# A change to a kernel

A Trainium2 kernel in raw Bass. Each change is traced through the code before it is run; then its result is given, and at the end why.

## The inputs

From the reference program:

~~~python
kernel_name = 'mk_adj_preln_d2_adj_r2_3a23d5'
_drawn_inputs = setup_inputs
def setup_inputs(seed: int=0):
    np.random.seed(seed)
    _w = jnp.asarray
    def _rec_inputs():
        import jax
        import jax.numpy as jnp
        _gk = jax.random.key(seed)
        x = -0.000929 + 1 * jax.random.normal(jax.random.fold_in(_gk, 1), (4096, 128), jnp.float32)
        _a = jax.random.bernoulli(jax.random.fold_in(_gk, 2), 0.00390625, (4096, 4096))
        _a = jnp.logical_or(_a, jnp.eye(4096, dtype=bool))
        _af = _a.astype(jnp.float32)
        adj = _af
        return (x, adj)
    x, adj = _rec_inputs()
    def _L0_gnn_setup():
        import jax, jax.numpy as jnp
        import numpy as np
        N, DIN, DOUT = (4096, 128, 128)
        NEG = -9000000000000000.0
        ALPHA = 0.2
        key = jax.random.key(seed)
        kx, ka, kw, ks, kr = jax.random.split(key, 5)
        X = jax.random.normal(kx, (N, DIN), dtype=jnp.float32)
        A = (jax.random.uniform(ka, (N, N)) < 0.01).astype(jnp.float32)
        A = A.at[jnp.arange(N), jnp.arange(N)].set(1.0)
        lim_w = float(np.sqrt(6.0 / (DIN + DOUT)))
        W = jax.random.uniform(kw, (DOUT, DIN), jnp.float32, -lim_w, lim_w)
        b = jnp.zeros((DOUT,), jnp.float32)
        lim_a = float(np.sqrt(6.0 / (DOUT + 1)))
        a_s = jax.random.uniform(ks, (DOUT, 1), jnp.float32, -lim_a, lim_a)
        a_r = jax.random.uniform(kr, (DOUT, 1), jnp.float32, -lim_a, lim_a)
        return {'X': X, 'A': A, 'W': W, 'b': b, 'a_s': a_s, 'a_r': a_r}
    _L0_gnn_all = _L0_gnn_setup()
    _L0_gnn_in = {k: v for k, v in _L0_gnn_all.items() if k in ('W', 'b', 'a_s', 'a_r')}
    del _L0_gnn_all
    def _L1_gnn_setup():
        import jax, jax.numpy as jnp
        import numpy as np
        N, D = (4096, 128)
        EDGE_PROB = 0.005
        COS_EPS = 1e-08
        key = jax.random.key(seed)
        kx, ka = jax.random.split(key)
        x = jax.random.normal(kx, (N, D), dtype=jnp.float32)
        adj = (jax.random.uniform(ka, (N, N)) < EDGE_PROB).astype(jnp.float32)
        return {'t': jnp.float32(0.0), 'x': x, 'adj': adj, 'alpha': jnp.float32(0.5), 'beta': jnp.float32(1.0)}
    _L1_gnn_all = _L1_gnn_setup()
    _L1_gnn_in = {k: v for k, v in _L1_gnn_all.items() if k in ('t', 'alpha', 'beta')}
    del _L1_gnn_all
    return {'x': x, 'adj': adj, 'L0_gnn_W': _L0_gnn_in['W'], 'L0_gnn_b': _L0_gnn_in['b'], 'L0_gnn_a_s': _L0_gnn_in['a_s'], 'L0_gnn_a_r': _L0_gnn_in['a_r'], 'L1_gnn_t': _L1_gnn_in['t'], 'L1_gnn_alpha': _L1_gnn_in['alpha'], 'L1_gnn_beta': _L1_gnn_in['beta']}
def setup_inputs(seed=0):
    import zlib
    import numpy as np
    out = dict(_drawn_inputs(seed))
    spreads = {'L0_gnn_b': (0.0, 0.1)}
    factors = {}
    for name, (base, spread) in spreads.items():
        noise = np.random.default_rng([zlib.crc32(name.encode()), seed]).standard_normal(out[name].shape)
        drawn = base * np.exp(spread * noise) if base else spread * noise
        out[name] = jnp.asarray(drawn.astype(out[name].dtype))
    for name, factor in factors.items():
        out[name] = (out[name] * factor).astype(out[name].dtype)
    return out
~~~

## The kernel

This version passes the check below. Parts that the changes do not touch are left out, as marked.

~~~python
from contextlib import ExitStack
import concourse.bass as bass
from concourse import mybir
ALU = mybir.AluOpType
ACT = mybir.ActivationFunctionType
F32 = mybir.dt.float32
F16 = mybir.dt.float16
BF16 = mybir.dt.bfloat16
U8 = mybir.dt.uint8
U16 = mybir.dt.uint16
F8 = mybir.dt.float8e5
AX = mybir.AxisListType
P = 128
SLOPE = 0.2
# ... lines 15 to 18 left out
H_SCALE = 64.0
EDGE = 1.0
EDGE_F8 = 2.0 ** -16
Y_SCALE = 64.0
# ... lines 23 to 30 left out
def gat_then_cosine_diffusion(nc, x, adjT, WT, params, out):
    N, D = x.shape
    T = N // P
    CW = 1024
    C = N // CW
    R = CW // P
    HW = CW // 2
    RH = R // 2
    A = D + 1
    BK = 3
    NT = C * T
    LOADS = 6
# ... lines 43 to 48 left out
    BANKS = [(k, min(BK, R - BK * k)) for k in range((R + BK - 1) // BK)]
    def wait(engine, semaphore, value):
        if not (isinstance(value, int) and value <= 0):
            engine.wait_ge(semaphore, value)
    with ExitStack() as ctx:
        def sb(name, shape, dt=F32):
            return ctx.enter_context(nc.sbuf_tensor(name, shape, dt))
        def sem(name):
            return ctx.enter_context(nc.semaphore(name))
        adj8 = sb("adj8", [P, NT, CW], U8)
        stage = sb("stage", [P, 4, CW])
        cbuf = sb("cbuf", [P, T * A])
        gbuf = sb("gbuf", [P, T, 2 * A], F16)
        res = sb("res", [P, T, D])
        wt = sb("wt", [P, 2, CW])
        degs = sb("degs", [P, 2, HW], U16)
        degb = sb("degb", [P, CW], BF16)
        ident = sb("ident", [P, P])
        ones = sb("ones", [P, P])
# ... lines 68 to 73 left out
        rstd = sb("rstd", [P, T])
        dis = sb("dis", [P, T])
# ... lines 76 to 80 left out
        vj = sb("vj", [P, T])
        gj = sb("gj", [P, T])
        rden = sb("rden", [P, R])
        sc = sb("sc", [P, 16])
        (C_RMAX, C_RTOP, C_M8R, C_M2R, C_PBS, C_BAS, C_EMA, C_SIG, C_MSIG,
         C_BSC, C_NB, C_E0, C_AS, C_T, C_BND, C_TAU) = range(16)
        def col(k):
            return sc[:, k:k + 1]
# ... lines 89 to 94 left out
        SHIFT = 16
        cb = cbuf[:, SHIFT:SHIFT + N]
        h1 = cbuf[:, SHIFT:SHIFT + N].rearrange("p (t d) -> p t d", d=D)
        hp = cbuf[:, :].bitcast(F16)[:, 0:T * (2 * D + 1)].rearrange("p (t a) -> p t a", a=2 * D + 1)
        late = flat(adj8[:, NT - T:NT, :]).bitcast(F32)
        h0T = late[:, 0:T * D]
        h0 = late[:, T * D:2 * T * D].rearrange("p (t d) -> p t d", d=D)
        wt3 = stage[:, 3, :]
        wk = flat(adj8[:, NT - T - 4:NT - T, :]).bitcast(F32)
# ... lines 104 to 109 stand in the diff
        w_sb, as_sb, bc_sb = wk[:, 0:P], wk[:, P:2 * P], wk[:, 2 * P:3 * P]
        ar_as = wk[:, 3 * P:3 * P + 2]
        alpha, beta = wk[:, 3 * P + 2:3 * P + 3], wk[:, 3 * P + 3:3 * P + 4]
        brow = wk[:, 3 * P + 4:4 * P + 5]
        wtr = wk[:, 4 * P + 8:4 * P + 8 + A]
        ws_sb = wk[:, 6 * P:7 * P]
        adj_words = flat(adj8[:, :, :]).bitcast(I32).rearrange("p (n i) -> p n i", i=CW // 4)
# ... lines 117 to 119 left out
        fin = flat(stage[:, 2:4, :])[:, 0:R * A].rearrange("p (r a) -> p r a", a=A)
        hnT = flat(gbuf[:, :, :])[:, 0:2 * N].rearrange("p (k i) -> p k i", k=2)
        hn = flat(degs[:, :, :]).bitcast(F16).rearrange("p (k t d) -> p k t d", k=2, d=D)
        tot = degb[:, :].bitcast(F32)[:, 0:A]
        hparts = wt[:, 1, :].bitcast(F16).rearrange("p (k t d) -> p k t d", k=2, d=D)
        ps = ctx.enter_context(nc.psum_tensor("ps", [P, 8, 512], F32))
        def area(k):
            return flat(ps[:, 2 * k:2 * k + 2, :])
        def first_bank(c):
            return BK * (c % 2)
        def acc(fb, r, width):
            b, o = bank(r)
            return ps[:, fb + b, o:o + width]
        cbp = area(3)
        D_BANKS = ((0, 1), (2, 6))
        def deg_cols(fb):
            return ps[:, fb + 2, 260:260 + R]
        def accs(fb, k, n):
# ... lines 138 to 143 stand in the diff
        x_loaded = [sem(f"x_loaded{q}") for q in range(C)]
        w_loaded = sem("w_loaded")
        adj_loaded = [sem(f"adj_loaded{s}") for s in range(LOADS)]
        c_placed = sem("c_placed")
        consts_ready = sem("consts_ready")
# ... lines 149 to 152 left out
        wprod_kept = sem("wprod_kept")
        abs_ready = sem("abs_ready")
        l1_psum = sem("l1_psum")
        g_scaled = sem("g_scaled")
        g_step = sem("g_step")
        nmr_ready = sem("nmr_ready")
        h0_ready = [sem(f"h0_ready{q}") for q in range(C)]
        h0T_psum = sem("h0T_psum")
# ... lines 161 to 166 stand in the diff
        rmax_one = sem("rmax_one")
        rmax_all = sem("rmax_all")
        shift_ready = sem("shift_ready")
        vg_ready = sem("vg_ready")
        first_c = sem("first_c")
        c_step = sem("c_step")
        scal_ready = sem("scal_ready")
        g_ready = sem("g_ready")
        c_ready = sem("c_ready")
# ... lines 176 to 206 left out
        at = adjT.rearrange("(t p) (c i) -> c t p i", p=P, i=CW)
        POW_LN0 = [q + 1 for q in range(C)]
        def POW_DIS(c):
            return C + 2 * c + 1
        def POW_LN1(c):
            return C + 2 * c + 2
        POW_NORM = (3 * C + 1, 3 * C + 2)
# ... lines 214 to 220 stand in the diff
        block = ctx.enter_context(nc.Block())
        @block.sync
        def _(sp):
            sp.dma_start(par_sb, params).then_inc(w_loaded, 16)
            sp.dma_start(wtr[:, 0:D], WT).then_inc(w_loaded, 16)
            for q in range(C):
                sp.dma_start(res[:, q * R:(q + 1) * R, :], xt[:, q * R:(q + 1) * R, :]).then_inc(x_loaded[q], 16)
            for sub in range(2 * C):
                sp.wait_ge(hn_split, sub + 1)
                for k in range(2):
                    sp.dma_start_transpose(
                        hnT[:, k, sub * HW:(sub + 1) * HW].rearrange("p (t i) -> p t i", i=P),
                        hn[:, k, :, :].rearrange("p t d -> p (t d)")).then_inc(hnT_turned, 16)
            pieces = [(c * R, (c + 1) * R) for c in range(C - 1)] + [(T - R, T - RH), (T - RH, T)]
            for k, (t0, t1) in enumerate(pieces):
                sp.wait_ge(out_ready, k + 1)
                sp.dma_start(ot[:, t0:t1, :], res[:, t0:t1, :]).then_inc(stored, 16)
            sp.wait_ge(stored, 16 * len(pieces))
        @block.gpsimd
        def _(pool):
            pool.memset(ident[:, :], 0.0).then_inc(consts_ready, 1)
            pool.memset(half[:, :], -0.5).then_inc(consts_ready, 1)
            pool.memset(ones[:, :], 1.0).then_inc(consts_ready, 1)
# ... lines 244 to 247 left out
            pool.affine_select(out=ident[:, :], in_=ident[:, :], compare_op=ALU.not_equal, fill=1.0, base=0,
                               pattern=[[-1, P]], channel_multiplier=1).then_inc(consts_ready, 1)
            def power(answer, dst, src, w):
                pool.wait_ge(pow_asked, answer)
                nc.gpsimd.tensor_tensor(dst[:, w], pow_in[:, src, w], half[:, w], ALU.pow).then_inc(pow_done, 1)
            def load(m):
                if m >= LOADS:
                    pool.wait_ge(adj_loaded[m % LOADS], 16 * (m // LOADS))
                c, t = m // TP, 2 * (m % TP)
# ... lines 257 to 269 stand in the diff
                pool.wait_ge(g_step, 2 * part + 1)
                nc.gpsimd.tensor_copy(high, product).then_inc(g_step, 1)
                pool.wait_ge(g_step, 2 * part + 2)
                nc.gpsimd.tensor_tensor(gbuf[:, t0:t1, A:A + D], product, high, ALU.subtract).then_inc(g_ready, 1)
            def count_edges(c, k):
                m = c * TP + k
                wait_loaded(pool, m)
                if k == 1:
                    wait(pool, degb_ready, c)
# ... lines 279 to 282 left out
                nc.gpsimd.tensor_tensor(degw, before, adj_words[:, 2 * m:2 * m + 2, :], ALU.add).then_inc(count_step, 1)
            for c in range(C):
                for k in range(TP):
                    m = c * TP + k
                    if m + LOADS < NT // 2:
                        if m + LOADS == (NT - T - 25) // 2:
                            pool.wait_ge(s_psum, C)
# ... lines 290 to 298 stand in the diff
                        power(POW_DIS(c - 1), dis, 1, chunk_cols[c - 1])
                    if c >= 1 and k == 5:
                        power(POW_LN1(c - 1), rstd, 0, chunk_cols[c - 1])
            power(POW_DIS(C - 1), dis, 1, chunk_cols[C - 1])
            power(POW_LN1(C - 1), rstd, 0, chunk_cols[C - 1])
            power(POW_NORM[0], invn, 2, slice(0, T - R))
            power(POW_NORM[1], invn, 2, chunk_cols[C - 1])
        @block.scalar
        def _(act):
            def normalize(dst, t):
                return nc.scalar.activation(dst, res[:, t, :], ACT.Relu, bias=nmr[:, t:t + 1], scale=rstd[:, t:t + 1])
            act.wait_ge(w_loaded, 16 * 2)
            nc.scalar.activation(abs_w, wtr[:, 0:D], ACT.Abs).then_inc(abs_ready, 1)
            act.wait_ge(wprod_ready, 1)
            nc.scalar.activation(wtr[:, D:A], ps[:, 7, 128:129], ACT.Copy).then_inc(wprod_kept, 1)
            nc.scalar.activation(brow[:, D:A], ps[:, 7, 130:131], ACT.Copy).then_inc(wprod_kept, 1)
            nc.scalar.activation(col(C_BAS), ps[:, 7, 131:132], ACT.Copy).then_inc(wprod_kept, 1)
            nc.scalar.activation(ws_sb, ps[:, 7, 0:P], ACT.Copy).then_inc(wprod_kept, 1)
            nc.scalar.activation(col(C_EMA), alpha, ACT.Exp, scale=-1.0).then_inc(scal_ready, 1)
            def norm0(q):
                act.wait_ge(nmr_ready, q + 1)
                for t in range(q * R, (q + 1) * R):
# ... lines 321 to 338 stand in the diff
                nc.scalar.activation(c_full(q), c_full(q), ACT.Exp, scale=-1.0).then_inc(c_step, 1)
                act.wait_ge(c_step, 3 * q - 1)
# ... lines 341 to 357 stand in the diff
            for f, w in enumerate(halves_of):
# ... lines 359 to 367 stand in the diff
                    ins = normalize(h1[:, c * R + r, :], c * R + r)
                if R - 1 in rows:
                    ins.then_inc(h1_ready, 1)
            def dis_h(q, rows=range(R)):
                act.wait_ge(pow_done, POW_DIS(q))
                for r in rows:
                    t = q * R + r
                    ins = nc.scalar.activation(dh[:, t, 0, :], h1[:, t, :], ACT.Copy, scale=dis[:, t:t + 1])
                if R - 1 in rows:
                    ins.then_inc(dh_hi, 1)
            def squares(q):
# ... lines 379 to 381 left out
                squared = flat(ps[:, 1:3, :]) if q < C - 1 else area(2)
                for t in range(R):
                    ins = nc.scalar.activation(squared[:, t * D:(t + 1) * D], h1[:, q * R + t, :], ACT.Square,
                                               accum_out=ssq[:, q * R + t:q * R + t + 1])
                ins.then_inc(ssq_ready, 1)
            for c in range(C - 1):
                place_c(c + 1)
# ... lines 389 to 395 stand in the diff
                squares(q)
            def make_hn(c, hf):
                wait(act, hnT_turned, 32 * (2 * c + hf))
                for t in range(RH):
                    tile = c * R + hf * RH + t
                    ins = nc.scalar.activation(hn[:, 0, t, :], row(h1, tile), ACT.Copy, scale=invn[:, tile:tile + 1])
                ins.then_inc(hn_ready, 1)
            def high_hp(c):
                wait(act, hp_ready, c)
                nc.scalar.activation(hparts[:, 0, :, :], h1[:, bass.ds(c * R, R), :], ACT.Copy,
                                     scale=H_SCALE).then_inc(hp_hi, 1)
# ... lines 407 to 424 left out
            def expo(n, par):
                act.wait_ge(z_ready, n + 1)
                nc.scalar.activation(area(par), area(par), ACT.Exp, bias=col(C_NB),
                                     scale=col(C_BSC)).then_inc(q_ready, 1)
            def y_high(n, par):
                act.wait_ge(y_ready, n + 1)
                wait(act, y_used, n - 1)
                nc.scalar.activation(yp[:, par, 0, :], wt[:, par, :], ACT.Copy,
                                     scale=Y_SCALE).then_inc(yhi_ready, 1)
# ... lines 434 to 438 left out
            def keep_sums(c):
                wait(act, out_ready, c)
                for k, n in BANKS:
                    if k < len(BANKS) - 1:
                        act.wait_ge(sums_ready, c * (len(BANKS) - 1) + k + 1)
                    else:
                        act.wait_ge(y_used, (c + 1) * T)
                    nc.scalar.activation(fin[:, k * BK:k * BK + n, :], accs(4, k, n), ACT.Copy).then_inc(sums_kept, 1)
# ... lines 447 to 462 left out
        def _(pe):
            pe.wait_ge(w_loaded, 16 * 2)
            pe.matmul(ps[:, 7, 0:P], w_sb, as_sb, start=True, stop=True)
            pe.matmul(ps[:, 7, 128:129], w_sb, ar_as[:, 0:1], start=True, stop=True)
            pe.matmul(ps[:, 7, 130:132], bc_sb, ar_as, start=True, stop=True).then_inc(wprod_ready, 1)
            pe.wait_ge(consts_ready, 7)
            pe.wait_ge(abs_ready, 1)
            pe.matmul(ps[:, 6, 0:D], ones[:, :], abs_w, start=True, stop=True).then_inc(l1_psum, 1)
            def keep_clock(n, b):
                for _ in range(n):
# ... lines 473 to 519 stand in the diff
                    n = c * T + t
                    pe.wait_ge(p_ready, 2 * k0 + n + 1)
                    low, high = (halves(weights(n))[:, k, :] for k in range(HALVES))
                    G = row(gbuf, 2 * k0 + t)
                    for r in range(R):
                        w = slice(r * P, (r + 1) * P)
                        pe.matmul(acc(fb, r, A), high[:, w], G[:, 0:A],
                                  start=t == 0 and isinstance(k0, int) and r % BK == 0, stop=False,
                                  skip_group_check=True)
                        pe.matmul(acc(fb, r, A), high[:, w], G[:, A:2 * A], start=False, stop=False,
                                  skip_group_check=True)
                        mm = pe.matmul(acc(fb, r, A), low[:, w], G[:, 0:A], start=False, stop=False,
                                       skip_group_check=True)
                    mm.then_inc(p_used, 1)
# ... lines 534 to 536 left out
            def degrees(c):
                pe.wait_ge(degb_ready, c + 1)
                for r in range(R):
                    mm = pe.matmul(deg_cols(first_bank(c))[:, r:r + 1], degb[:, r * P:(r + 1) * P], onesb[:, 0:1],
                                   start=r == 0, stop=r == R - 1, skip_group_check=True)
                mm.then_inc(deg_psum, 1)
# ... lines 543 to 549 stand in the diff
                        attend(0, k)
                    for q in range(2, C):
                        pe.wait_ge(g_ready, q + 1)
                        attend_three(0, 4 + 3 * (q - 2))
                        pe.wait_ge(c_step, 3 * q - 5)
                        scores(q)
                    pe.wait_ge(g_ready, len(G_PARTS))
# ... lines 557 to 573 left out
            def diffuse(c, hf, t):
                if t % R == 0:
                    pe.wait_ge(dh_lo, t // R + 1)
                edges = adj8[:, c * T + t, hf * HW:(hf + 1) * HW].bitcast(F8)
                for r in range(RH):
                    mm = pe.matmul(ps[:, D_BANKS[hf][r // 2], (r % 2) * 2 * D:(r % 2 + 1) * 2 * D],
                                   edges[:, r * P:(r + 1) * P], dh[:, t, :, :].rearrange("p k d -> p (k d)"),
                                   start=t == 0 and r % 2 == 0, stop=t == T - 1, skip_group_check=True)
                if t == T - 1:
                    mm.then_inc(d_psum[hf], 1)
# ... lines 584 to 595 left out
            def cosine(c, t, n, par):
                wait(pe, y_ready, n - 1)
                if isinstance(n, int) and n < 2:
                    pe.wait_ge(d_free[par], C)
                for a, b in ((0, 0), (0, 1), (1, 0)):
                    for f in range(CW // 512):
                        mm = pe.matmul(ps[:, 2 * par + f, :], hnT[:, a, bass.ds(t * P, P)],
                                       hnT[:, b, bass.ds(c * CW + f * 512, 512)],
                                       start=(a, b) == (0, 0), stop=a == 1, skip_group_check=True)
                mm.then_inc(z_ready, 1)
            def weigh(t, n, par, c=None):
                first, last = c is not None and t == 0, c is not None and t == T - 1
                pe.wait_ge(ylo_ready, n + 1)
                for r in range(R):
                    if first and r % BK == 0:
                        wait(pe, sums_kept, ((c - 1) * len(BANKS) + r // BK + 1) if c >= 1 else 0)
                    hi, lo = (yp[:, par, k, r * P:(r + 1) * P] for k in range(2))
                    pe.matmul(acc(4, r, A), hi, hp[:, t, 0:A], start=first and r % BK == 0, stop=False,
                              skip_group_check=True)
                    pe.matmul(acc(4, r, D), hi, hp[:, t, A:A + D], start=False, stop=False, skip_group_check=True)
                    mm = pe.matmul(acc(4, r, A), lo, hp[:, t, 0:A], start=False, stop=False, skip_group_check=True)
                    if last and r % BK == BK - 1:
                        mm.then_inc(sums_ready, 1)
                mm.then_inc(y_used, 1)
            def sum_h1(tiles):
                for t in tiles:
                    pe.matmul(ps[:, 7, 0:A], ones16[:, :], hp[:, t, 0:A], start=(t == 0), stop=False,
                              skip_group_check=True)
                    mm = pe.matmul(ps[:, 7, 0:D], ones16[:, :], hp[:, t, A:A + D], start=False, stop=(t == T - 1),
                                   skip_group_check=True)
                if T - 1 in tiles:
                    mm.then_inc(tot_psum, 1)
# ... lines 628 to 635 left out
            for c in range(C):
# ... lines 637 to 644 left out
                for t in range(T - 4, T):
# ... lines 646 to 648 left out
                    elif c + 1 < C:
# ... lines 650 to 652 left out
        def _(dve):
            class Chain:
                def __init__(self, semaphore, base=0):
                    self.semaphore, self.base, self.k = semaphore, base, 0
                def link(self, ins):
                    self.k += 1
                    ins.then_inc(self.semaphore, 1)
                    dve.wait_ge(self.semaphore, self.base + self.k)
            pro = Chain(dve_step)
            def row_stats(c, rows):
                for t in rows:
                    ins = nc.vector.bn_stats(bst[:, t, :], res[:, c * R + t, :])
                pro.link(ins)
            def ask_rstd(c, m=0):
                for t in range(R):
                    ins = nc.vector.bn_aggr(mv[:, m, t, :], bst[:, t, :])
                pro.link(ins)
                nc.vector.tensor_scalar(pow_in[:, 0, c * R:(c + 1) * R], mv[:, m, :, 1], LN_EPS, None,
                                        ALU.add).then_inc(pow_asked, 1)
# ... lines 672 to 674 left out
            def mean_shift(c, answer, m=0):
                dve.wait_ge(pow_done, answer)
                w = slice(c * R, (c + 1) * R)
                nc.vector.scalar_tensor_tensor(out=nmr[:, w], in0=mv[:, m, :, 0], scalar=-1.0, in1=rstd[:, w],
                                               op0=ALU.mult, op1=ALU.mult).then_inc(nmr_ready, 1)
            def center(q, m):
                w = slice(q * R, (q + 1) * R)
                pro.link(nc.vector.tensor_tensor(h0[:, w, :], res[:, w, :],
                                                 mv[:, m, :, 0:1].broadcast_to([P, R, D]), ALU.subtract))
            def norm0(q):
                dve.wait_ge(pow_done, POW_LN0[q])
                w = slice(q * R, (q + 1) * R)
                nc.vector.scalar_tensor_tensor(
                    out=h0[:, w, :], in0=h0[:, w, :], scalar=0.0, in1=rstd[:, w].unsqueeze(2).broadcast_to([P, R, D]),
# ... lines 689 to 699 stand in the diff
            dve.wait_ge(l1_psum, 1)
            pro.link(nc.vector.scalar_tensor_tensor(out=bound, in0=ps[:, 6, 0:D], scalar=H_MAX, in1=abs_b,
                                                    op0=ALU.mult, op1=ALU.add))
            pro.link(nc.vector.tensor_reduce(col(C_BND), bound, AX.X, ALU.max))
            pro.link(nc.vector.tensor_scalar(col(C_BND), col(C_BND), TINY, None, ALU.max))
            nc.vector.reciprocal(col(C_TAU), col(C_BND))
            dve.wait_ge(x_loaded[0], 16)
            statistics(0, 0)
            dve.wait_ge(x_loaded[1], 16)
            statistics(1, 1)
            mean_shift(0, POW_LN0[0], 0)
            dve.wait_ge(x_loaded[2], 16)
            statistics(2, 0)
            mean_shift(1, POW_LN0[1], 1)
            dve.wait_ge(x_loaded[3], 16)
            statistics(3, 1)
            center(2, 0)
            norm0(2)
# ... lines 718 to 724 stand in the diff
            nc.vector.tensor_scalar(col(C_MSIG), col(C_SIG), -1.0, -1.0, ALU.mult, ALU.add)
# ... lines 726 to 754 stand in the diff
                pro.link(nc.vector.scalar_tensor_tensor(out=gbuf[:, :, A + D], in0=gj[:, :], scalar=G_SCALE,
                                                        in1=gbuf[:, :, D], op0=ALU.mult, op1=ALU.subtract))
                nc.vector.tensor_scalar(gj[:, :], gj[:, :], col(C_TAU), G_SCALE, ALU.mult,
                                        ALU.mult).then_inc(g_scaled, 1)
            def pack_v():
                dve.wait_ge(vg_ready, 1)
                pro.link(nc.vector.tensor_scalar(halves(disd[:, :])[:, 1, :], vj[:, :], P_SCALE * BELOW, None, ALU.mult))
                pro.link(nc.vector.scalar_tensor_tensor(out=halves(disd[:, :])[:, 0, :], in0=vj[:, :], scalar=P_SCALE,
                                                        in1=halves(disd[:, :])[:, 1, :], op0=ALU.mult,
                                                        op1=ALU.subtract))
            def first_low_c():
                for f in range(2):
                    w = slice(f * HW, (f + 1) * HW)
                    dve.wait_ge(first_c, f + 5)
# ... lines 769 to 775 stand in the diff
                nc.vector.scalar_tensor_tensor(out=words[:, 0, :], in0=c_full(q), scalar=P_SCALE, in1=words[:, 1, :],
                                               op0=ALU.mult, op1=ALU.subtract).then_inc(c_ready, 1)
            def edge_weights(c, t):
                n = c * T + t
                wait_loaded(dve, n // 2)
                wait(dve, p_used, n + 1 - BUFFERS)
                nc.vector.scalar_tensor_tensor(out=weights(n), in0=cbp,
                                               scalar=disd[:, t:t + 1], in1=adj8[:, n, :],
                                               op0=ALU.max, op1=ALU.mult).then_inc(p_ready, 1)
            def sum_counts(c):
                dve.wait_ge(count_step, (c + 1) * (TP - 1))
                wait(dve, deg_psum, c)
                even, odd = (degs[:, k, :].bitcast(U8) for k in range(2))
                nc.vector.tensor_tensor(degb[:, :], even, odd, ALU.add).then_inc(degb_ready, 1)
# ... lines 790 to 795 left out
            def ask_dis(c):
                dve.wait_ge(deg_psum, c + 1)
                nc.vector.tensor_scalar(pow_in[:, 1, c * R:(c + 1) * R], deg_cols(first_bank(c)), EDGE,
                                        1.0 / (EDGE * DH_SCALE ** 2), ALU.max, ALU.mult).then_inc(pow_asked, 1)
            def invert_den(c):
                dve.wait_ge(p_used, (c + 1) * T)
                dve.wait_ge(deg_psum, c + 1)
                for k, n in BANKS:
                    ins = nc.vector.reciprocal(rden[:, k * BK:k * BK + n], accs(first_bank(c), k, n)[:, :, D])
                pro.link(ins)
                pro.link(nc.vector.tensor_scalar(rden[:, :], rden[:, :], col(C_BND), None, ALU.mult))
            def add_attention(c, rows):
                fb = first_bank(c)
                for r in rows:
                    dst = res[:, c * R + r, :]
                    ins = nc.vector.scalar_tensor_tensor(out=dst, in0=acc(fb, r, D), scalar=rden[:, r:r + 1], in1=dst,
                                                         op0=ALU.mult, op1=ALU.add)
                if R - 1 in rows:
                    ins.then_inc(acc_free, 1)
            def dis_h_low(q, rows=range(R)):
                dve.wait_ge(dh_hi, q + 1)
                for t in rows:
                    t += q * R
                    ins = nc.vector.scalar_tensor_tensor(out=dh[:, t, 1, :], in0=h1[:, t, :], scalar=dis[:, t:t + 1],
                                                         in1=dh[:, t, 0, :], op0=ALU.mult, op1=ALU.subtract)
                if R - 1 in rows:
                    ins.then_inc(dh_lo, 1)
            low, high = range(R // 2), range(R // 2, R)
# ... lines 824 to 831 stand in the diff
            low_c(1)
            edge_pairs(0, 10, 13)
            low_c(2)
# ... lines 835 to 841 stand in the diff
                invert_den(c - 1)
                add_attention(c - 1, low)
                edge_pair(c, 3)
                add_attention(c - 1, high)
                ask_dis(c - 1)
# ... lines 847 to 863 left out
            def take_diffusion(chain, c, hf, part):
                dve.wait_ge(d_psum[hf], c + 1)
                for r in range(RH):
                    tile = c * R + hf * RH + r
                    o = (r % 2) * 2 * D + part * D
                    ins = nc.vector.scalar_tensor_tensor(
                        out=row(res, tile), in0=ps[:, D_BANKS[hf][r // 2], o:o + D], scalar=disd[:, bass.ds(tile, 1)],
                        in1=row(res, tile), op0=ALU.mult, op1=ALU.add)
                if part:
                    chain.link(ins)
                else:
                    ins.then_inc(d_free[hf], 1)
            def split_hn(c, hf):
                dve.wait_ge(hn_ready, 2 * c + hf + 1)
                for t in range(RH):
                    tile = c * R + hf * RH + t
                    ins = nc.vector.scalar_tensor_tensor(out=hn[:, 1, t, :], in0=row(h1, tile),
                                                         scalar=invn[:, bass.ds(tile, 1)], in1=hn[:, 0, t, :],
                                                         op0=ALU.mult, op1=ALU.subtract)
                ins.then_inc(hn_split, 1)
            def drop_h1(chain, c):
                w = bass.ds(c * R, R)
                chain.link(nc.vector.scalar_tensor_tensor(out=res[:, w, :], in0=h1[:, w, :], scalar=col(C_MSIG),
                                                          in1=res[:, w, :], op0=ALU.mult, op1=ALU.add))
# ... lines 888 to 892 left out
            def place_hp(c):
# ... lines 894 to 896 left out
                nc.vector.tensor_copy(hp[:, w, A:A + D], hparts[:, 1, :, :]).then_inc(hp_ready, 1)
# ... lines 898 to 906 left out
            def ask_norms(which, w):
                dve.wait_ge(ssq_ready, C - 1 + which)
                nc.vector.tensor_scalar(pow_in[:, 2, w], ssq[:, w], COS_EPS ** 2, 1.0 / HN_SCALE ** 2,
                                        ALU.max, ALU.mult).then_inc(pow_asked, 1)
# ... lines 911 to 938 left out
            def mask(n, par):
                dve.wait_ge(q_ready, n + 1)
                wait(dve, ylo_ready, n - 1)
                nc.vector.scalar_tensor_tensor(out=wt[:, par, :], in0=area(par), scalar=col(C_E0),
                                               in1=adj8[:, n, :], op0=ALU.subtract, op1=ALU.mult).then_inc(y_ready, 1)
            def y_low(n, par):
                dve.wait_ge(yhi_ready, n + 1)
                nc.vector.scalar_tensor_tensor(out=yp[:, par, 1, :], in0=wt[:, par, :], scalar=Y_SCALE,
                                               in1=yp[:, par, 0, :], op0=ALU.mult,
                                               op1=ALU.subtract).then_inc(ylo_ready, 1)
            def take_sums(c):
                dve.wait_ge(out_ready, c)
                for k, n in BANKS:
                    if k < len(BANKS) - 1:
                        dve.wait_ge(sums_ready, c * (len(BANKS) - 1) + k + 1)
                    else:
                        dve.wait_ge(y_used, (c + 1) * T)
                    ins = nc.vector.tensor_tensor(fin[:, k * BK:k * BK + n, :], accs(4, k, n),
                                                  tot[:, :].unsqueeze(1).broadcast_to([P, n, A]), ALU.add)
                pro.link(ins)
            def add_tot(c, rows):
                dve.wait_ge(sums_kept, (c + 1) * len(BANKS))
# ... lines 961 to 966 left out
            def finish(c, rows):
                for r in rows:
                    dst = res[:, c * R + r, :]
                    ins = nc.vector.scalar_tensor_tensor(out=dst, in0=fin[:, r, 0:D], scalar=rden[:, r:r + 1],
                                                         in1=dst, op0=ALU.mult, op1=ALU.add)
                if R - 1 in rows or c == C - 1:
                    ins.then_inc(out_ready, 1)
# ... lines 974 to 1034 left out
~~~

## The check

Each version is built for the chip and then run in the instruction-level simulator with its race detector on. The run must end, and the outputs must be finite and agree with the reference within bounds. A version can fail by a data race, a semaphore race, a deadlock, NaN or inf, wrong values, a read of memory that it has not written, or a refusal by the build. The simulator fills memory that was never written with NaN and refuses most reads of bytes that still belong to an earlier tile.

## Change 1, to the kernel above

~~~diff
--- before.py
+++ after.py
@@ -104,6 +104,7 @@
         wk2 = flat(adj8[:, NT - T - 8:NT - T - 4, :]).bitcast(F32)
         abs_w, bound, abs_b = (wk2[:, k * P:(k + 1) * P] for k in range(3))
         H32 = flat(adj8[:, NT - T - 25:NT - T - 8, :]).bitcast(F32)[:, 0:T * A].rearrange("p (t a) -> p t a", a=A)
+        ranks = dis
         def c_full(q):
             return stage[:, q % (C - 1), :]
         par_sb = wk[:, 0:4 * P + 4]
@@ -138,6 +139,7 @@
             return ps[:, fb + k, 0:n * A].rearrange("p (r a) -> p r a", a=A)
         BUFFERS = 3
         EARLY = 4
+        FINISH = (6, 10, 14)
         def weights(n):
             b = n % BUFFERS
             return wt3 if b == 2 else wt[:, b, :]
@@ -161,6 +163,9 @@
         h0T_ready = sem("h0T_ready")
         H_psum = sem("H_psum")
         H_kept = sem("H_kept")
+        H_kept_act = sem("H_kept_act")
+        r_psum = sem("r_psum")
+        G_split = sem("G_split")
         s_psum = sem("s_psum")
         rmax_part = sem("rmax_part")
         rmax_row = sem("rmax_row")
@@ -214,7 +219,9 @@
         FIRST_GROUPS = [(hf, 2 * q + g) for q in range(T // (2 * GROUP)) for hf in range(2) for g in range(2)]
         def last(c):
             return isinstance(c, int) and c == C - 1
-        H_BANK = (4, 4, 0, 4)
+        H_AREA = (0, 1, 2, 2)
+        TURNS = (0, 2, 1, 3)
+        R_COL = 420
         G_PARTS = [(0, 2), (2, R)] + [(q * R, (q + 1) * R) for q in range(1, C)]
         def wait_loaded(engine, m):
             engine.wait_ge(adj_loaded[m % LOADS], 16 * (m // LOADS + 1))
@@ -257,13 +264,18 @@
                 pool.dma_start(adj8[:, 2 * m:2 * m + 2, :],
                                at[c, t:t + 2].rearrange("t p i -> p t i")).then_inc(adj_loaded[m % LOADS], 16)
             chunk_cols = [slice(q * R, (q + 1) * R) for q in range(C)]
-            power(POW_LN0[0], rstd, 0, chunk_cols[0])
-            pool.wait_ge(x_loaded[C - 1], 16)
-            for m in range(LOADS):
-                load(m)
-            for q in range(1, C):
+            for q in range(C):
                 power(POW_LN0[q], rstd, 0, chunk_cols[q])
-            def make_G(part, t0, t1):
+                if q >= 1:
+                    load(2 * q - 2)
+                    load(2 * q - 1)
+            def finish_G(part):
+                t0, t1 = G_PARTS[part]
+                pool.wait_ge(G_split, part - 1)
+                nc.gpsimd.tensor_tensor(gbuf[:, t0:t1, A:A + D], H32[:, t0:t1, 0:D], gbuf[:, t0:t1, 0:D],
+                                        ALU.subtract).then_inc(g_ready, 1)
+            def make_G(part):
+                t0, t1 = G_PARTS[part]
                 product, high = H32[:, t0:t1, 0:D], gbuf[:, t0:t1, 0:D]
                 nc.gpsimd.tensor_tensor(product, product, gj[:, t0:t1].unsqueeze(2).broadcast_to([P, t1 - t0, D]),
                                         ALU.mult).then_inc(g_step, 1)
@@ -290,9 +302,11 @@
                         load(m + LOADS)
                     if m == EARLY:
                         pool.wait_ge(g_scaled, 1)
-                        pool.wait_ge(H_kept, C)
-                        for part, (t0, t1) in enumerate(G_PARTS):
-                            make_G(part, t0, t1)
+                        pool.wait_ge(H_kept, 1)
+                        make_G(0)
+                        make_G(1)
+                    if m in FINISH:
+                        finish_G(2 + FINISH.index(m))
                     if k >= 1:
                         count_edges(c, k)
                     if c >= 1 and k == 3:
@@ -321,18 +335,29 @@
                     ins = normalize(h0[:, t, :], t)
                 ins.then_inc(h0_ready[q], 1)
             def keep_h0T(q):
-                act.wait_ge(h0T_psum, q + 1)
-                nc.scalar.activation(h0T[:, q * CW:(q + 1) * CW], area(q % 2), ACT.Copy).then_inc(h0T_ready, 1)
+                k = TURNS.index(q)
+                act.wait_ge(h0T_psum, k + 1)
+                nc.scalar.activation(h0T[:, q * CW:(q + 1) * CW], area(k % 2), ACT.Copy).then_inc(h0T_ready, 1)
             norm0(0)
             keep_h0T(0)
             norm0(1)
-            for q in range(1, C):
+            for q in TURNS[1:]:
                 keep_h0T(q)
-            act.wait_ge(shift_ready, 1)
+            def keep_H_act(q):
+                act.wait_ge(H_psum, q + 1)
+                nc.scalar.activation(H32[:, q * R:(q + 1) * R, 0:D],
+                                     area(H_AREA[q]).rearrange("p (t d) -> p t d", d=D), ACT.Copy).then_inc(H_kept_act, 1)
+            def split_G(part):
+                t0, t1 = G_PARTS[part]
+                for t in range(t0, t1):
+                    ins = nc.scalar.activation(gbuf[:, t, 0:D], H32[:, t, 0:D], ACT.Copy, scale=gj[:, t:t + 1])
+                for t in range(t0, t1):
+                    ins = nc.scalar.activation(H32[:, t, 0:D], H32[:, t, 0:D], ACT.Copy, scale=gj[:, t:t + 1])
+                ins.then_inc(G_split, 1)
             def c_exp(q):
                 act.wait_ge(s_psum, q + 1)
                 if q == C - 1:
-                    act.wait_ge(c_ready, 1)
+                    act.wait_ge(c_ready, 2)
                 nc.scalar.activation(c_full(q), area(2), ACT.Relu, bias=col(C_PBS),
                                      scale=1 - SLOPE).then_inc(c_step, 1)
                 act.wait_ge(c_step, 3 * q - 2)
@@ -341,17 +366,19 @@
                 nc.scalar.activation(halves(cb[:, q * CW:(q + 1) * CW])[:, 1, :], c_full(q), ACT.Copy,
                                      scale=P_SCALE * BELOW).then_inc(c_step, 1)
             def place_c(q):
-                act.wait_ge(c_ready, q + 1)
+                act.wait_ge(c_ready, q + 2)
                 wait(act, p_ready, q * T)
                 nc.scalar.activation(cbp, cb[:, q * CW:(q + 1) * CW], ACT.Copy).then_inc(c_placed, 1)
             halves_of = [slice(f * HW, (f + 1) * HW) for f in range(2)]
             act.wait_ge(s_psum, 1)
+            act.wait_ge(shift_ready, 1)
             for w in halves_of:
-                nc.scalar.activation(c_full(0)[:, w], area(0)[:, w], ACT.Relu, bias=col(C_PBS),
+                nc.scalar.activation(c_full(0)[:, w], area(2)[:, w], ACT.Relu, bias=col(C_PBS),
                                      scale=1 - SLOPE).then_inc(first_c, 1)
-            nc.scalar.activation(vj[:, :], H32[:, :, D], ACT.Exp, bias=col(C_M8R),
+            act.wait_ge(shift_ready, 2)
+            nc.scalar.activation(vj[:, :], ranks[:, :], ACT.Exp, bias=col(C_M8R),
                                  scale=1 - SLOPE).then_inc(vg_ready, 1)
-            nc.scalar.activation(gj[:, :], H32[:, :, D], ACT.Exp, bias=col(C_M2R), scale=SLOPE).then_inc(vg_ready, 1)
+            nc.scalar.activation(gj[:, :], ranks[:, :], ACT.Exp, bias=col(C_M2R), scale=SLOPE).then_inc(vg_ready, 1)
             for f, w in enumerate(halves_of):
                 act.wait_ge(first_c, f + 1)
                 nc.scalar.activation(c_full(0)[:, w], c_full(0)[:, w], ACT.Exp, scale=-1.0).then_inc(first_c, 1)
@@ -359,9 +386,20 @@
                 act.wait_ge(first_c, f + 3)
                 nc.scalar.activation(halves(cb[:, w])[:, 1, :], c_full(0)[:, w], ACT.Copy,
                                      scale=P_SCALE * BELOW).then_inc(first_c, 1)
+            for f, w in enumerate(halves_of):
+                act.wait_ge(c_ready, f + 1)
+                nc.scalar.activation(cbp[:, w], cb[:, w], ACT.Copy).then_inc(c_placed, 1)
             nc.scalar.activation(col(C_E0), col(C_NB), ACT.Exp).then_inc(scal_ready, 1)
+            keep_H_act(2)
+            act.wait_ge(g_scaled, 1)
+            act.wait_ge(H_kept, 2)
+            split_G(2)
+            keep_H_act(3)
             for q in range(1, C):
                 c_exp(q)
+                if q < C - 1:
+                    act.wait_ge(H_kept_act, q)
+                    split_G(q + 2)
             def norm1(c, rows=range(R)):
                 act.wait_ge(nmr_ready, 3 + c)
                 for r in rows:
@@ -389,7 +427,7 @@
                 norm1(c)
                 act.wait_ge(h1_ready, c + 1)
                 if c == 0:
-                    act.wait_ge(c_ready, C)
+                    act.wait_ge(c_ready, C + 1)
                 dis_h(c)
             act.wait_ge(acc_free, C - 1)
             for q in range(C - 1):
@@ -473,47 +511,63 @@
                     pe.matmul(ps[:, b, 0:P], ones16[:, :], ones16[:, :], start=True, stop=True)
             def turn_h0(q):
                 pe.wait_ge(h0_ready[q], 1)
-                if q >= 2:
-                    pe.wait_ge(h0T_ready, q - 1)
+                k = TURNS.index(q)
+                wait(pe, h0T_ready, k - 1)
                 for t in range(R):
-                    mm = pe.transpose(area(q % 2)[:, t * P:(t + 1) * P], h0[:, q * R + t, :], ident[:, :])
+                    mm = pe.transpose(area(k % 2)[:, t * P:(t + 1) * P], h0[:, q * R + t, :], ident[:, :])
                 mm.then_inc(h0T_psum, 1)
             def project(q):
-                pe.wait_ge(h0T_ready, q + 1)
                 if q == 0:
-                    pe.wait_ge(wprod_kept, 4)
+                    pe.wait_ge(h0T_ready, 3)
+                if q == 1:
+                    pe.wait_ge(h0T_ready, C)
                 if q == 2:
-                    pe.wait_ge(h0T_ready, C)
-                elif q >= 1:
-                    pe.wait_ge(H_kept, (q + 1) // 2)
-                for t in range(R):
-                    mm = pe.matmul(acc(H_BANK[q], t, A), h0T[:, (q * R + t) * P:(q * R + t + 1) * P], wtr,
+                    pe.wait_ge(first_c, 2)
+                if q == 3:
+                    pe.wait_ge(H_kept_act, 1)
+                for f in range(2):
+                    for t in range(f * RH, (f + 1) * RH):
+                        pe.matmul(area(H_AREA[q])[:, t * D:(t + 1) * D],
+                                  h0T[:, (q * R + t) * P:(q * R + t + 1) * P], wtr[:, 0:D],
+                                  start=t == f * RH, stop=False, skip_group_check=True)
+                    mm = pe.matmul(area(H_AREA[q])[:, f * HW:(f + 1) * HW], ones[0:1, :],
+                                   brow[0:1, 0:D].unsqueeze(1).broadcast_to([1, RH, D]),
+                                   start=False, stop=True, skip_group_check=True)
+                mm.then_inc(H_psum, 1)
+            def rank(q):
+                pe.wait_ge(h0T_ready, TURNS.index(q) + 1)
+                for t in range(q * R, (q + 1) * R):
+                    mm = pe.matmul(ps[:, 7, R_COL + t:R_COL + t + 1], h0T[:, t * P:(t + 1) * P], wtr[:, D:A],
                                    start=True, stop=True)
-                mm.then_inc(H_psum, 1)
+                mm.then_inc(r_psum, 1)
             def scores(q, parts=range(CW // 512)):
                 for f in parts:
-                    mm = pe.matmul(ps[:, (0 if q == 0 else 4) + f, :], ws_sb,
+                    mm = pe.matmul(ps[:, 4 + f, :], ws_sb,
                                    h0T[:, q * CW + f * 512:q * CW + (f + 1) * 512], start=True, stop=True)
                 if CW // 512 - 1 in parts:
                     mm.then_inc(s_psum, 1)
             keep_clock(110, 3)
             turn_h0(0)
+            keep_clock(14, 3)
+            pe.wait_ge(wprod_kept, 4)
+            rank(0)
+            scores(0)
+            keep_clock(8, 3)
+            turn_h0(2)
+            turn_h0(1)
+            rank(2)
+            turn_h0(3)
+            rank(1)
             project(0)
-            turn_h0(1)
-            turn_h0(2)
-            project(1)
-            turn_h0(3)
-            project(2)
-            project(3)
-            pe.wait_ge(H_kept, 3)
-            scores(0, (0,))
+            rank(3)
             pe.wait_ge(rmax_part, 1)
             pe.transpose(ps[0:1, 7, 256:256 + P], col(C_RMAX), ident[:, :]).then_inc(rmax_row, 1)
-            scores(0, (1,))
             pe.wait_ge(rmax_one, 1)
             pe.matmul(ps[:, 7, 400:401], ones[0:1, :], sc[0:1, C_RTOP:C_RTOP + 1],
                       start=True, stop=True).then_inc(rmax_all, 1)
-            keep_clock(150, 2)
+            project(1)
+            project(2)
+            keep_clock(70, 1)
             def attend(c, k, k0=0):
                 fb = first_bank(c)
                 for t in (2 * k, 2 * k + 1):
@@ -543,7 +597,10 @@
             for c in range(C):
                 if c == 0:
                     pe.wait_ge(g_ready, 1)
+                    pe.wait_ge(H_kept, 2)
                     attend(0, 0)
+                    project(3)
+                    pe.wait_ge(H_kept_act, 2)
                     scores(1)
                     pe.wait_ge(g_ready, 2)
                     for k in range(1, 4):
@@ -689,11 +746,8 @@
                     op0=ALU.max, op1=ALU.mult).then_inc(h0_ready[q], 1)
             def keep_H(q):
                 dve.wait_ge(H_psum, q + 1)
-                for k, n in BANKS:
-                    t0 = q * R + k * BK
-                    ins = nc.vector.tensor_tensor(H32[:, t0:t0 + n, :], accs(H_BANK[q], k, n),
-                                                  brow.unsqueeze(1).broadcast_to([P, n, A]), ALU.add)
-                ins.then_inc(H_kept, 1)
+                nc.vector.tensor_copy(H32[:, q * R:(q + 1) * R, 0:D],
+                                      area(H_AREA[q]).rearrange("p (t d) -> p t d", d=D)).then_inc(H_kept, 1)
             dve.wait_ge(w_loaded, 16 * 2)
             pro.link(nc.vector.scalar_tensor_tensor(out=abs_b, in0=brow[:, 0:D], scalar=-1.0, in1=brow[:, 0:D],
                                                     op0=ALU.mult, op1=ALU.max))
@@ -718,7 +772,6 @@
             center(3, 1)
             norm0(3)
             dve.wait_ge(wprod_kept, 4)
-            keep_H(0)
             dve.wait_ge(scal_ready, 1)
             pro.link(nc.vector.tensor_scalar(col(C_T), col(C_EMA), 1.0, None, ALU.add))
             pro.link(nc.vector.reciprocal(col(C_SIG), col(C_T)))
@@ -726,29 +779,19 @@
             nc.vector.tensor_scalar(col(C_BSC), beta, 1.0 / HN_SCALE ** 2, None, ALU.mult)
             nc.vector.scalar_tensor_tensor(out=col(C_NB), in0=beta, scalar=-1.0, in1=beta, op0=ALU.mult, op1=ALU.min)
             pro.link(nc.vector.tensor_scalar(col(C_AS), col(C_BAS), 1 - SLOPE, None, ALU.mult))
-            for q in range(1, C - 1):
-                keep_H(q)
-            dve.wait_ge(H_psum, C)
-            for k, n in BANKS:
-                t0 = (C - 1) * R + k * BK
-                ins = nc.vector.tensor_tensor(H32[:, t0:t0 + n, D], accs(H_BANK[-1], k, n)[:, :, D],
-                                              brow[:, D:A].broadcast_to([P, n]), ALU.add)
-            pro.link(ins)
-            nc.vector.tensor_reduce(col(C_RMAX), H32[:, :, D], AX.X, ALU.max).then_inc(rmax_part, 1)
-            def keep_last(k, n):
-                t0 = (C - 1) * R + k * BK
-                return nc.vector.tensor_tensor(H32[:, t0:t0 + n, 0:D], accs(H_BANK[-1], k, n)[:, :, 0:D],
-                                               brow[:, 0:D].unsqueeze(1).broadcast_to([P, n, D]), ALU.add)
-            keep_last(*BANKS[0])
+            keep_H(0)
+            dve.wait_ge(r_psum, C)
+            pro.link(nc.vector.tensor_scalar(ranks[:, :], ps[:, 7, R_COL:R_COL + T], brow[:, D:A], None, ALU.add))
+            nc.vector.tensor_reduce(col(C_RMAX), ranks[:, :], AX.X, ALU.max).then_inc(rmax_part, 1)
             dve.wait_ge(rmax_row, 1)
             nc.vector.tensor_reduce(sc[0:1, C_RTOP:C_RTOP + 1], ps[0:1, 7, 256:256 + P], AX.X,
                                     ALU.max).then_inc(rmax_one, 1)
-            keep_last(*BANKS[1])
             dve.wait_ge(rmax_all, 1)
-            nc.vector.tensor_scalar(col(C_M2R), ps[:, 7, 400:401], -SLOPE, None, ALU.mult)
-            pro.link(nc.vector.tensor_scalar(col(C_M8R), ps[:, 7, 400:401], -(1 - SLOPE), None, ALU.mult))
-            nc.vector.tensor_tensor(col(C_PBS), col(C_AS), col(C_M8R), ALU.subtract).then_inc(shift_ready, 1)
-            keep_last(*BANKS[2]).then_inc(H_kept, 1)
+            nc.vector.scalar_tensor_tensor(out=col(C_PBS), in0=ps[:, 7, 400:401], scalar=1 - SLOPE, in1=col(C_AS),
+                                           op0=ALU.mult, op1=ALU.add).then_inc(shift_ready, 1)
+            nc.vector.tensor_scalar(col(C_M8R), ps[:, 7, 400:401], -(1 - SLOPE), None, ALU.mult)
+            nc.vector.tensor_scalar(col(C_M2R), ps[:, 7, 400:401], -SLOPE, None, ALU.mult).then_inc(shift_ready, 1)
+            keep_H(1)
             def weigh_ones():
                 dve.wait_ge(vg_ready, 2)
                 pro.link(nc.vector.tensor_scalar(gbuf[:, :, D], gj[:, :], G_SCALE, None, ALU.mult))
@@ -769,7 +812,7 @@
                     words = halves(cb[:, w])
                     ins = nc.vector.scalar_tensor_tensor(out=words[:, 0, :], in0=c_full(0)[:, w], scalar=P_SCALE,
                                                          in1=words[:, 1, :], op0=ALU.mult, op1=ALU.subtract)
-                ins.then_inc(c_ready, 1)
+                    ins.then_inc(c_ready, 1)
             def low_c(q):
                 dve.wait_ge(c_step, 3 * q)
                 words = halves(cb[:, q * CW:(q + 1) * CW])
@@ -824,8 +867,7 @@
             pack_v()
             weigh_ones()
             first_low_c()
-            dve.wait_ge(c_ready, 1)
-            pro.link(nc.vector.tensor_copy(cbp, cb[:, 0:CW]))
+            dve.wait_ge(c_placed, 2)
             for k in range(4):
                 edge_pair(0, k)
             edge_pairs(0, 4, 10)
@@ -835,7 +877,7 @@
             edge_pairs(0, 13)
             for c in range(1, C):
                 sum_counts(c - 1)
-                dve.wait_ge(c_placed, c)
+                dve.wait_ge(c_placed, c + 2)
                 edge_pair(c, 0)
                 edge_pair(c, 1)
                 edge_pair(c, 2)
~~~

### Trace

1. Hunks in order.
- `ranks = dis` gives the [P, T] tile `dis` a second, earlier use.
- `FINISH = (6, 10, 14)` names pool trips.
- Semaphores `H_kept_act`, `r_psum`, `G_split` are added.
- `H_AREA = (0, 1, 2, 2)`, `TURNS = (0, 2, 1, 3)`, `R_COL = 420` replace `H_BANK`.
- Pool: the `x_loaded[C - 1]` wait goes, loads 0..5 interleave with `power`, `make_G` serves parts 0 and 1, `finish_G` the rest.
- ACT: `keep_h0T` follows TURNS; `keep_H_act`, `split_G` and the two cbp half copies are new; c_ready waits rise by one.
- PE: `turn_h0` reordered, `project` gains a bias matmul, `rank` is new, `scores(0)` moves to banks 4 and 5, and project(3) sits after attend(0, 0).
- DVE: `keep_H` becomes a copy for chunks 0 and 1, ranks come from bank 7, C_PBS is rewritten, and c_ready is raised per half; `c_placed` replaces the DVE copy.

2. Sizes: T=32, R=8, C=4, CW=1024, HW=512, RH=4, NT=128. NT//2=64 loads over C chunks makes TP=16. `area(k)` is banks 2k and 2k+1, so areas 0..3 are banks 0-1, 2-3, 4-5, 6-7, and cbp is 6-7.

3. Transposes. `k = TURNS.index(q)`: q=0 goes to area 0, q=2 to area 1, q=1 (k=2) to area 0 after `wait(pe, h0T_ready, 1)`, and q=3 to area 1 after h0T_ready 2. ACT keeps 0, 2, 1, 3 with h0T_psum 1, 2, 3, 4. Every reuse follows the ACT read of that area. h0_ready for q=2 and 3 comes from DVE `norm0`, which precedes `dve.wait_ge(wprod_kept, 4)` and needs nothing from the turns. `keep_clock(14, 3)` and `(8, 3)` write bank 3 before anything there is of use.

4. Does `rank` share bank 7 with a reader? It writes columns 420..451, clear of 0..131, 256..383 and 400. ACT reads of bank 7 end at `wprod_kept` 4, awaited before rank(0). rank(0) waits h0T_ready 1, rank(2) 2, rank(1) 3, rank(3) 4: each chunk is in h0T by then. DVE reads only after `dve.wait_ge(r_psum, C)`. The next PE write to bank 7 waits rmax_part, which follows that read; the one after waits rmax_one. DVE's three column-400 reads end with shift_ready 2. No pair collides.

5. `project` arithmetic. For f=0, t=0..3 fill columns 0..511, one bank, with start only at t=0. By the Trainium skill's PSUM page, start clears the bits of the whole bank, so t=1..3 overwrite and set their bits; the bias matmul with start=False then adds over all 512. Its K is 1: `ones[0:1, :]` against `brow[0:1, 0:D]` repeated 4 times, giving b on every row. brow's row arrives with w_loaded, awaited by PE. The moving operand is three-dimensional and the output flat, 4×128 against 512; the counts agree and a repeat step of zero is a read. What the builder asks beyond that is not printed.

6. Area reuse by project. project(0) in area 0 waits h0T_ready 3, after chunk 1's keep. project(1) in area 1 waits h0T_ready 4. project(2) in area 2 waits first_c 2, that is both Relu reads of scores(0). project(3) waits H_kept_act 1, the read of project(2). scores(1) waits H_kept_act 2. scores(2) waits c_step 1 and scores(3) c_step 4, both Relu completions. All closed.

7. Does `keep_clock(70, 1)` trample chunk 0 in bank 1? PE passed `rmax_part`, raised by DVE after `keep_H(0)` with a linked instruction between. The read is over. attend(0, 0) writes banks 0 to 2 and waits `H_kept` 2, so chunk 1 in banks 2-3 is read as well.

8. Ranks and shift. `ranks` is written by a linked tensor_scalar with one PSUM tensor and an SBUF pointer scalar; brow[:, D:A] is ACT's, covered by wprod_kept 4. C_PBS = 0.8·r + C_AS equals the former C_AS − C_M8R. Relu waits shift_ready 1; vj and gj wait 2, after M8R and M2R. When does pool overwrite `dis`? POW_DIS(0) waits an ask by DVE that follows vg_ready waits, so ACT's reads are past.

9. First cbp. `first_low_c` now increments inside the loop: c_ready 1 and 2. ACT waits f+1 and copies a half into bank 6, then 7. DVE waits c_placed 2 before edge_pair(0, 0). low_c(1) makes 3, which place_c(1) awaits as q+2; all four chunks make 5 = C+1. c_placed reaches 3 at place_c(1), awaited as c+2. c_exp(3) reuses stage 0, read by both halves, and waits c_ready 2. Counts agree; a wait on these in unprinted lines cannot be ruled out.

10. G. Parts 0 and 1 are tiles 0..7, chunk 0, so H_kept 1 suffices. split_G(2) takes chunk 1 after g_scaled and H_kept 2; split_G(3) takes chunk 2 after H_kept_act 1; split_G(4) takes chunk 3 after 2. Each writes fp16 high, then scales H32 in place on the same engine. Attend k=4..6 (tiles 8..13) needs 3, k=7..9 (tiles 14..19) needs 4. The ones column of gbuf is DVE's, ordered through g_scaled. Column D of H32 is now unwritten, and no printed reader remains.

11. Can it lock? Pool at m=4 needs g_scaled and H_kept 1, both from DVE before edge weights. That gives g_ready 1; PE attends tiles 0 and 1, needing loads 0..., already issued, and cbp. ACT meanwhile does keep_H_act(2) and split_G(2), then waits H_psum 4. project(3) needs only H_kept_act 1 and attend(0, 0), whose p_ready comes from DVE. Pool at m=6 needs G_split 1: available before ACT blocks. At m=10 it needs G_split 2, after c_exp(1), after s_psum 2, which needs no later G. At m=14 it needs G_split 3, after c_exp(2), after scores(2); PE reaches that after tiles 8..13, needing g_ready 3 and loads up to 6, issued by m=0. scores(3) needs g_ready 4 from m=10. No cycle. DVE's keep_H(1) waits project(1), which PE issues after rmax_all, already fed by DVE; also acyclic.

12. Overwriting by loads. H32 spans tiles 71..87; load 35 is issued at m=29 after s_psum 4. Pool's last H32 read is at m=14, and POW_DIS(0) at m=19 waits DVE after `p_used` 32, hence PE after g_ready 5. wk, brow and h0T lie higher; project(3) and the ranks precede scores(3). The early loads 0..5 touch tiles 0..11 only, so losing the x_loaded wait exposes nothing.

13. Weighing: no fault follows from the printed lines. The riskiest new access is PE's project(2) into banks 4-5 under ACT's Relu reads of scores(0), closed by `pe.wait_ge(first_c, 2)`; next is the three-dimensional bias operand at build. The forecast is a pass, the remaining doubt lying with the builder and with left-out lines.

Verdict before the run: it passes the check (chance of passing: 82 in 100).

### Result

The version passed the check. It also gave the right result on a Trainium2 chip.

## Why change 1 passed

A near version failed with a data race:

~~~text
PsumBankConflict: PSUM bank conflict (core 0): Activation READ(ps) and the earlier PE WRITE(ps) both use PSUM bank 0, partitions 0-31, and nothing orders them: the earlier instruction is PE instruction #166 and engine Activation is only synchronized with PE instructions through #162.
Prior Instruction I-1111 :  PE Matmult out=[dt.float32@ps_set+384:[[4096, 128], [1, 128]]] in=[dt.float32@ident_set:[[128, 128], [1, 128]], dt.float32@adj8_set+30080:[[32768, 128], [1, 128]]] start_tensor_calc=True stop_tensor_calc=True is_transpose=True tile_size=(128, 128) tile_position=(0, 0) 
[cut]
~~~

From that version to this one:

~~~diff
--- before.py
+++ after.py
@@ -336,6 +336,7 @@
                 ins.then_inc(h0_ready[q], 1)
             def keep_h0T(q):
-                act.wait_ge(h0T_psum, TURNS.index(q) + 1)
-                nc.scalar.activation(h0T[:, q * CW:(q + 1) * CW], area(q % 2), ACT.Copy).then_inc(h0T_ready, 1)
+                k = TURNS.index(q)
+                act.wait_ge(h0T_psum, k + 1)
+                nc.scalar.activation(h0T[:, q * CW:(q + 1) * CW], area(k % 2), ACT.Copy).then_inc(h0T_ready, 1)
             norm0(0)
             keep_h0T(0)
@@ -398,5 +399,5 @@
                 c_exp(q)
                 if q < C - 1:
-                    act.wait_ge(H_kept_act, q + 1)
+                    act.wait_ge(H_kept_act, q)
                     split_G(q + 2)
             def norm1(c, rows=range(R)):
@@ -567,5 +568,5 @@
             project(1)
             project(2)
-            keep_clock(70, 3)
+            keep_clock(70, 1)
             def attend(c, k, k0=0):
                 fb = first_bank(c)
~~~

The riskiest edit is the reordered transposes through two PSUM areas. `TURNS = (0, 2, 1, 3)` makes PE write chunk 2 second, into `area(k % 2)` with k=1. `keep_h0T` must read by the same turn: `k = TURNS.index(q)`, `act.wait_ge(h0T_psum, k + 1)`, `area(k % 2)`. Chunk 1 then reuses area 0 only after `wait(pe, h0T_ready, k - 1)`, which proves ACT's read of chunk 0 done.

The near version waited for the right turn but read `area(q % 2)`. For q=2 that is area 0, while PE, needing h0T_ready 1 only, writes chunk 1 there. The message fits: bank 0, PE transpose at offset 384 (t=3). Counting the printed PE calls, #162 ends chunk 2's eight transposes, so t=3 of chunk 1 is #166. The printed part does not name the ACT instruction, but only `keep_h0T(2)` waits for #162 and reads bank 0. The skill's PSUM page makes two engines on one bank and quadrant an error.

The other near lines were not run past this. `H_kept_act` ends at 2, so `q + 1` at q=2 would wait for 3 for ever. `keep_clock(70, 3)` would write over a tile of chunk 1 of project(1) with nothing ordering it after `keep_H(1)`; bank 1 instead was read by `keep_H(0)`, ahead of `rmax_part` on DVE's queue.

The trace in hindsight. The forecast was right. Step 3 decided it: it paired PE's and ACT's areas turn by turn (0, 2, 1, 3 in areas 0, 1, 0, 1), just where the near version broke. Step 7 closed the bank of `keep_clock(70, 1)`, and step 10 took H_kept_act as 1 and 2, the values the corrected waits need. Step 5 left the builder's view of the repeated bias operand open; the pass settles it. Step 9 left unprinted waits on c_ready and c_placed open; the pass settles those too. Step 10's tile ranges guess the unprinted body of `attend_three`.

To carry over. When a change reorders chunks through alternating PSUM areas, check that producer and consumer both pick the area and the semaphore value from the position in the new order, not from the chunk number.
